# A change to a kernel

A Trainium2 kernel in raw Bass. Each change is traced through the code before it is run; then its result is given, and at the end why.

## The inputs

The reference program's inputs, by name, type and shape:

~~~text
x: float32 [96, 1024]
src: int32 [3168]
dst: int32 [3168]
edge_type_5: int32 [3168]
L0_gnn_edge_type_weights: float32 [4]
L0_gnn_wq: float32 [1024, 1024]
L0_gnn_bq: float32 [1024]
L0_gnn_wk: float32 [1024, 1024]
L0_gnn_bk: float32 [1024]
L0_gnn_wv: float32 [1024, 1024]
L0_gnn_bv: float32 [1024]
L0_gnn_wiq: float32 [1024, 1024]
L0_gnn_biq: float32 [1024]
L0_gnn_wik: float32 [1024, 1024]
L0_gnn_bik: float32 [1024]
L0_gnn_wiv: float32 [1024, 1024]
L0_gnn_biv: float32 [1024]
L0_gnn_wo: float32 [1024, 1024]
L0_gnn_bo: float32 [1024]
L0_ffn_gate_w: float32 [8, 1024]
L0_ffn_w1: float32 [8, 4096, 1024]
L0_ffn_w2: float32 [8, 1024, 4096]
~~~

## The kernel

This version passes the check below. Parts that the changes do not touch are left out, as marked.

~~~python
from contextlib import ExitStack
import numpy as np
import concourse.bass as bass
from concourse import mybir
F32 = mybir.dt.float32
F16 = mybir.dt.float16
I32 = mybir.dt.int32
ALU = mybir.AluOpType
ACT = mybir.ActivationFunctionType
AX = mybir.AxisListType
P = 128
N = 96
D = 1024
KT = D // P
HEADS = 16
HD = D // HEADS
E = 8
F = 4 * D
EDGES = 3168
EC = EDGES // N
EG = 5
NG = -(-EC // EG)
HALF = 512
SLOTS = 32
OVER = (2 * N) // (SLOTS + 1)
JOBS = E + OVER + 1
# ... lines 27 to 77 stand in the diff
        xT = sb("xT", [P, KT, N])
        qvT = sb("qvT", [P, KT, N])
        koT = sb("koT", [P, KT, N])
        qk2T = sb("qk2T", [P, 2 * KT * N])
        q2Tv = qk2T[:, 0:KT * N].rearrange("p (k n) -> p k n", n=N)
        k2Tv = qk2T[:, KT * N:].rearrange("p (k n) -> p k n", n=N)
        v2 = qk2T[0:N, 0:D]
        attn = sb("attn", [P, HEADS * N])
        attnT = sb("attnT", [P, HEADS * N])
        attnv = attn[0:N, :].rearrange("p (h m) -> p h m", m=N)
        attnTv = attnT[0:N, :].rearrange("p (h m) -> p h m", m=N)
        h_s = qvT[:, :, :].rearrange("p k n -> p (k n)")[:, 0:HALF]
# ... lines 90 to 95 stand in the diff
        tri16 = sb("tri16", [N, N], F16)
        iota_i = sb("iota_i", [N, N], I32)
        iota_f = sb("iota_f", [N, N])
        iota16 = sb("iota16", [N, N], F16)
        code_i = sb("code_i", [N, EC], I32)
# ... lines 101 to 103 left out
        cols16 = sb("cols16", [N, 3, EC], F16)
        ec = sb("ec", [N, 6, EC])
        kv16 = sb("kv16", [N, EC], F16)
# ... lines 107 to 111 left out
        colb = sb("colb", [P, 5, KT])
        gate_w = sb("gate_w", [P, KT, E])
        stat = sb("stat", [N, 2, 6])
        mv = sb("mv", [N, 2])
        std = sb("std", [N, 1])
# ... lines 117 to 126 stand in the diff
        table = sb("table", [1, 1 + OVER], I32)
        bank = [ctx.enter_context(nc.psum_tensor(f"bank{b}", [P, HALF], F32)) for b in range(8)]
        ps_h, ps_t, ps_y, ps_o = bank[0], bank[1], bank[2:4], bank[4:6]
        def quarter(b, rows=P, n=4):
# ... lines 131 to 142 stand in the diff
        pool_step = sem("pool_step")
        dve_step = sem("dve_step")
        act_step = sem("act_step")
        rows_read = sem("rows_read")
        var_ready, std_ready = sem("var_ready"), sem("std_ready")
# ... lines 148 to 154 stand in the diff
        proj_read = sem("proj_read")
        score_done, score_sub, score_exp = sem("score_done"), sem("score_sub"), sem("score_exp")
        probs_ready, probsT_done, probsT_ready = sem("probs_ready"), sem("probsT_done"), sem("probsT_ready")
        v2_done, v2_ready = sem("v2_done"), sem("v2_ready")
        pv_done, oT_ready = sem("pv_done"), sem("oT_ready")
# ... lines 160 to 199 stand in the diff
                with sp_.Fori(E, jobs) as job:
# ... lines 201 to 210 stand in the diff
            pool.memset(ones[:, :], 1.0).then_inc(pool_step, 1)
            pool.memset(ident[:, :], 1.0).then_inc(pool_step, 1)
            pool.memset(pair16[:, :], 1.0).then_inc(pool_step, 1)
            pool.iota(iota_i[:, :], [[1, N]], base=0, channel_multiplier=0).then_inc(pool_step, 1)
            pool.iota(code_i[:, :], [[SHIFT, EC]], base=0, channel_multiplier=0).then_inc(pool_step, 1)
            pool.wait_ge(pool_step, 5)
            pool.affine_select(out=ident[:, :], in_=ident[:, :], compare_op=ALU.is_equal, fill=0.0, base=0,
                               pattern=[[1, P]], channel_multiplier=-1).then_inc(const_ready, 1)
            pool.affine_select(out=upper[:, :], in_=ones[:, :], compare_op=ALU.is_gt, fill=0.0, base=0,
                               pattern=[[1, N]], channel_multiplier=-1).then_inc(const_ready, 1)
            pool.memset(pair16[0:1, :], float(N)).then_inc(const_ready, 1)
            pool.tensor_copy(iota_f[:, :], iota_i[:, :]).then_inc(const_ready, 1)
# ... lines 223 to 232 stand in the diff
            act.dma_start(etw[:, :], etw_d.to_broadcast([N, 4])).then_inc(etw_in, 16)
            act.dma_start(colb[:, :, :], colb_d).then_inc(colb_in, 16)
            act.dma_start(gate_w[:, :, :], gate_d).then_inc(gate_in, 16)
            act.dma_start(x2[:, :], bo_d.to_broadcast([N, D])).then_inc(bo_in, 16)
# ... lines 237 to 246 stand in the diff
            nc.scalar.activation(sp[:, 2, :], sp[:, 1, :], ACT.Ln, bias=1.0).then_inc(etw_ln, 1)
            act.wait_ge(colb_in, 16)
            banks = {Q: (2, 3), K: (4, 5), Q2: (6, 7), V: (2, 3), K2: (4, 5)}
# ... lines 250 to 262 stand in the diff
                nc.scalar.activation(s, s, ACT.Exp).then_inc(score_exp, 1)
            for b in range(4):
                act.wait_ge(probsT_done, b + 1)
                nc.scalar.copy(attnTv[:, 4 * b:4 * b + 4, :], quarter(bank[(0, 1, 6, 7)[b]], N)).then_inc(probsT_ready, 1)
# ... lines 267 to 292 stand in the diff
            def step(ins):
                count[0] += 1
                return ins.then_inc(dve_step, 1)
            def steps_done():
                dve.wait_ge(dve_step, count[0])
            tt, ts, stt = nc.vector.tensor_tensor, nc.vector.tensor_scalar, nc.vector.scalar_tensor_tensor
            def layernorm(n, src, done):
                for h in range(2):
                    step(nc.vector.bn_stats(stat[:, h, :], src[:, h * HALF:(h + 1) * HALF]))
                steps_done()
                nc.vector.bn_aggr(mv[:, :], stat[:, :, :].rearrange("p a b -> p (a b)")).then_inc(var_ready, 1)
                dve.wait_ge(std_ready, n)
# ... lines 305 to 310 stand in the diff
            step(ts(sp[:, 3, :], etw[:, :], -1.0, None, ALU.mult))
            steps_done()
            step(tt(sp[:, 3, :], sp[:, 3, :], etw[:, :], ALU.max))
            steps_done()
            ts(sp[:, 0, :], sp[:, 3, :], -1.0, None, ALU.mult).then_inc(etw_abs, 1)
            dve.wait_ge(etw_abs, 1)
            step(ts(sp[:, 3, :], etw[:, :], 0.0, None, ALU.max))
            dve.wait_ge(rows_in, 16)
            nc.vector.tensor_copy(rows16, rows_i).then_inc(rows_ready, 1)
# ... lines 320 to 326 stand in the diff
            cell, cls, code, dup, keep, t8 = (ec[:, i, :] for i in range(6))
            step(stt(cell, cols[:, 0, :], float(N), cols[:, 1, :], ALU.mult, ALU.add))
            step(ts(cls, cols[:, 2, :], 0.0, 4.0, ALU.is_equal, ALU.mult))
            step(nc.vector.tensor_copy(t8, code_i[:, :]))
            steps_done()
            step(tt(cls, cls, cols[:, 2, :], ALU.add))
            for g in range(NG):
                a, n = g * EG, min(EG, EC - g * EG)
                dve.wait_ge(cell_done, g + 1)
                ins = tt(same[:, a:a + n, :], edge_bank(bank[g % 2], n),
# ... lines 337 to 344 stand in the diff
            step(nc.vector.tensor_reduce(dup, same, AX.X, ALU.max))
            step(tt(code, cls, t8, ALU.add))
# ... lines 347 to 353 stand in the diff
            dve.wait_ge(etw_ln, 1)
            step(tt(etw[:, :], sp[:, 3, :], sp[:, 2, :], ALU.add))
            for g in range(NG):
                n = min(EG, EC - g * EG)
# ... lines 358 to 365 left out
                nc.vector.nop().then_inc(map_read, 1)
# ... lines 367 to 382 left out
            for b in range(4):
                s = attnv[:, 4 * b:4 * b + 4, :]
                dve.wait_ge(score_done, b + 1)
# ... lines 386 to 390 left out
                tt(s, s, smx[:, b, :, None].to_broadcast([N, 4, N]), ALU.subtract).then_inc(score_sub, 1)
            for b in range(4):
                s = attnv[:, 4 * b:4 * b + 4, :]
                dve.wait_ge(score_exp, b + 1)
                step(nc.vector.tensor_reduce(ssum[:, b, :], s, AX.X, ALU.add))
                steps_done()
                step(nc.vector.reciprocal(ssum[:, b, :], ssum[:, b, :]))
                steps_done()
# ... lines 399 to 438 stand in the diff
            step(nc.vector.reciprocal(r1[:, 5:6], r1[:, 4:5]))
            steps_done()
            step(tt(r1[:, 6:7], r1[:, 5:6], r1[:, 3:4], ALU.mult))
# ... lines 442 to 457 stand in the diff
                steps_done()
            step(tt(spare, start, extra, ALU.add))
# ... lines 460 to 554 stand in the diff
                    pe.nop().then_inc(gnn_used, 1)
            def transposes(src, dst_banks, rows_in, done):
                for b in range(2):
                    for t in range(4):
                        last = nc.tensor.transpose(bank[dst_banks[b]][:, P * t:P * t + rows_in],
                                                   src[:, P * (4 * b + t):P * (4 * b + t + 1)], ident[0:N, 0:N])
                    last.then_inc(done, 1)
            def map_groups(groups):
                for g in groups:
                    b = bank[(0, 1, 6, 7)[g % 4]]
                    if g >= 4:
                        pe.wait_ge(map_read, g - 3)
                    for t in range(g * EG, min(EC, g * EG + EG)):
                        c = (t - g * EG) * N
                        last = mm(b[0:N, c:c + N], src1h[:, t, :], dst1h[:, t, :], start=True, stop=True)
                    last.then_inc(map_done, 1)
            pe.wait_ge(const_ready, 6)
# ... lines 572 to 575 left out
            for g in range(NG):
                a, n = g * EG, min(EG, EC - g * EG)
                if g >= 2:
# ... lines 579 to 603 stand in the diff
                    h = 8 * (b // 2) + 2 * c + b % 2
                    r = slice(HD * (h % 2), HD * (h % 2) + HD)
                    last = mm(bank[(0, 1, 6, 7)[b]][0:N, P * c:P * c + N], q2Tv[r, h // 2, :], k2Tv[r, h // 2, :],
                              start=True, stop=True)
                last.then_inc(score_done, 1)
            project(V2, qvT, v2_done)
            for b in range(4):
                pe.wait_ge(probs_ready, b + 1)
                for c in range(4):
                    last = nc.tensor.transpose(bank[(0, 1, 6, 7)[b]][0:N, P * c:P * c + N], attnv[:, 4 * b + c, :],
                                               ident[0:N, 0:N])
                last.then_inc(probsT_done, 1)
            pe.wait_ge(v2_ready, 2)
            for half in range(2):
                for par in range(2):
                    b = 2 * half + par
                    pe.wait_ge(probsT_ready, b + 1)
                    for c in range(4):
                        h = 8 * half + 2 * c + par
                        last = mm(bank[4 + half][HD * par:HD * par + HD, P * c:P * c + N],
                                  v2[:, HD * h:HD * h + HD], attnTv[:, 4 * b + c, :], start=True, stop=True)
                last.then_inc(pv_done, 1)
# ... lines 626 to 628 left out
            for h in range(2):
                mm(ps_o[h][0:N, :], ident[0:N, 0:N], x2[:, h * HALF:(h + 1) * HALF], start=True, stop=False,
                   skip_group_check=True)
            pe.wait_ge(x3_ready, 1)
            transposes(xn, (0, 1), N, x3T_done)
            pe.wait_ge(x3T_ready, 2)
            pe.wait_ge(gate_in, 16)
            for k in range(KT):
# ... lines 637 to 710 stand in the diff
        "cols": edges.reshape(3, EC, N).transpose(2, 0, 1),
        "etw": g["edge_type_weights"].reshape(1, 4),
        "gnn_w": gnn,
        "colb": colb,
        "biv": g["biv"].reshape(1, D),
# ... lines 716 to 733 left out
~~~

## The check

Each version is built for the chip and then run in the instruction-level simulator with its race detector on. The run must end, and the outputs must be finite and agree with the reference within bounds. A version can fail by a data race, a semaphore race, a deadlock, NaN or inf, wrong values, a read of memory that it has not written, or a refusal by the build. The simulator fills memory that was never written with NaN and refuses most reads of bytes that still belong to an earlier tile.

## Change 1, to the kernel above

~~~diff
--- before.py
+++ after.py
@@ -27,51 +27,43 @@
 UNITS = 2
 UF = F // UNITS
 CT = UF // P // 4
-CHUNK = 4096
+CHUNK = 2048
 W1C = KT * UF // CHUNK
 W2C = (UF // P) * D // CHUNK
-RING = 8
-EXTRA = 2
-GSLOTS = RING + EXTRA
+RING = 16
+EXTRA = 4
+SLOTS_ALL = RING + EXTRA
 PER_JOB = UNITS * (W1C + W2C)
+AGAIN = PER_JOB - SLOTS_ALL
 EPS = 1e-5
 FAR = -1e30
 SCALE = 1.0 / 8.0
 SHIFT = 8
 assert EC * N == EDGES and W1C + W2C == RING and HD * HEADS == D and SCALE * SCALE * HD == 1.0
-assert UF == 4 * HALF and CT * 4 * P == UF and JOBS * SLOTS <= HALF
+assert UF == 4 * HALF and CT * 4 * P == UF and W1C == KT and W2C == 2 * CT and 0 < AGAIN <= RING
 Q, K, Q2, V, K2, V2, O = range(7)
-NGC = 14
+GC = 4
+CW = D // GC
+NGC = 7 * GC
 def gslot(g):
-    return (g + GSLOTS - 4) % GSLOTS
+    return (g - (NGC - SLOTS_ALL)) % SLOTS_ALL
+def first_slot(c):
+    return c % SLOTS_ALL
 def gnn_moe_kernel(nc, x_d, rows_d, cols_d, etw_d, gnn_w_d, colb_d, biv_d, bo_d, gate_d, w1_d, w2_d, out_d):
     with ExitStack() as ctx:
         def sb(name, shape, dt=F32):
             return ctx.enter_context(nc.sbuf_tensor(name, shape, dt))
         def sem(name):
             return ctx.enter_context(nc.semaphore(name))
-        ring = sb("ring", [P, GSLOTS * CHUNK])
+        ring = sb("ring", [P, SLOTS_ALL * CHUNK])
         def slot(s, n=1):
             return ring[:, s * CHUNK:(s + n) * CHUNK]
-        rows_i = slot(3)[0:2, 0:EDGES].bitcast(I32)
-        early = slot(4, 2).bitcast(F16)
+        rows_i = slot(6, 2)[0:2, 0:EDGES].bitcast(I32)
+        early = slot(8, 4).bitcast(F16)
         rows16 = early[0:2, 0:EDGES]
         same = early[0:N, EDGES:2 * EDGES].rearrange("p (t j) -> p t j", j=N)
         src1h = early[0:N, 2 * EDGES:3 * EDGES].rearrange("p (t j) -> p t j", j=N)
         dst1h = early[0:N, 3 * EDGES:4 * EDGES].rearrange("p (t j) -> p t j", j=N)
-        late = slot(RING, EXTRA)
-        o0 = KT * JOBS * SLOTS
-        o1 = o0 + JOBS * N
-        o2 = o1 + JOBS * P
-        o3 = o2 + JOBS * SLOTS
-        o4 = o3 + KT * SLOTS
-        xg_all = late[:, 0:o0].rearrange("p (k j s) -> p k j s", k=KT, s=SLOTS)
-        sc_all = late[:, o0:o1].rearrange("p (j n) -> p j n", n=N)
-        selg = late[0:N, o1:o2].rearrange("p (j c s) -> p j c s", j=JOBS, s=SLOTS)
-        sel = late[0:N, o2:o3].rearrange("p (j s) -> p j s", s=SLOTS)
-        xg = late[:, o3:o4].rearrange("p (k s) -> p k s", s=SLOTS)
-        sc = late[:, o4:o4 + N]
-        assert o4 + N <= EXTRA * CHUNK
         x = sb("x", [N, D])
         xn = sb("xn", [N, D])
         x2 = sb("x2", [N, D])
@@ -90,6 +82,11 @@
         h_T = koT[:, :, :].rearrange("p k n -> p (k n)")[:, 0:HALF]
         y_s = attn[:, 0:D]
         out_s = attnT[0:N, 0:D]
+        xg = attn[:, D:D + 256].rearrange("p (k s) -> p k s", s=SLOTS)
+        ov = attn[0:N, D + 256:D + 256 + 4 * OVER * E].rearrange("p (i k e) -> p i k e", i=4, e=E)
+        pair = attnT[0:N, D:D + 2 * E * E].rearrange("p (i e f) -> p i e f", i=2, f=E)
+        sel = attnT[0:N, D + 256:D + 256 + N]
+        selg = attnT[0:N, D + 384:D + 512].rearrange("p (c s) -> p c s", s=SLOTS)
         ident = sb("ident", [P, P])
         upper = sb("upper", [N, N])
         ones = sb("ones", [N, N])
@@ -117,10 +114,12 @@
         rstd = sb("rstd", [N, 1])
         smx = sb("smx", [N, 4, 4])
         ssum = sb("ssum", [N, 4, 4])
+        warm = sb("warm", [1, 1])
         rt = sb("rt", [N, 16, E])
         r1 = sb("r1", [N, 16])
-        ov = sb("ov", [N, 4, OVER, E])
         kk = sb("kk", [N, OVER, E])
+        sc = sb("sc", [P, N])
+        lower_i = sb("lower_i", [N, E, E], I32)
         jp = sb("jp", [N, JOBS])
         jg = sb("jg", [N, JOBS])
         ot = sb("ot", [N, 3, OVER])
@@ -131,12 +130,15 @@
             return b[0:rows, :].rearrange("p (q c) -> p q c", c=P)[:, 0:n, 0:N]
         def edge_bank(b, t):
             return b[0:N, 0:t * N].rearrange("p (t j) -> p t j", j=N)
-        def gather_bank(k):
-            return bank[(0, 1, 6, 7)[k % 4]][:, 0:JOBS * SLOTS].rearrange("p (j s) -> p j s", s=SLOTS)
+        gather_at = [(6, N * k) if k < 5 else (7, N * (k - 5)) for k in range(KT)]
+        def gathered(b, n):
+            return bank[b][:, 0:n * N].rearrange("p (k c) -> p k c", c=N)[:, :, 0:SLOTS]
+        ps_sc = bank[7][:, 384:384 + N]
+        assert 3 * N <= 384 and 5 * N <= HALF
         x_in, rows_in, cols_in, etw_in, colb_in, gate_in, biv_in, bo_in = (
             sem(s) for s in ("x_in", "rows_in", "cols_in", "etw_in", "colb_in", "gate_in", "biv_in", "bo_in"))
         gnn_in = [sem(f"gnn_in{g}") for g in range(NGC)]
-        ring_in = [sem(f"ring_in{s}") for s in range(RING)]
+        ring_in = [sem(f"ring_in{s}") for s in range(SLOTS_ALL)]
         gnn_used = sem("gnn_used")
         chunk_used = sem("chunk_used")
         const_ready = sem("const_ready")
@@ -148,7 +150,7 @@
         xn_ready, xT_done, xT_ready = sem("xn_ready"), sem("xT_done"), sem("xT_ready")
         rows_ready = sem("rows_ready")
         cell_done, same_done = sem("cell_done"), sem("same_done")
-        onehot_ready, kv_ready, code_ready = sem("onehot_ready"), sem("kv_ready"), sem("code_ready")
+        code_ready = sem("code_ready")
         map_done, map_read = sem("map_done"), sem("map_read")
         etw_exp, etw_ln = sem("etw_exp"), sem("etw_ln")
         etw_abs = sem("etw_abs")
@@ -160,40 +162,47 @@
         o_done, x2_ready = sem("o_done"), sem("x2_ready")
         x3_ready, x3T_done, x3T_ready = sem("x3_ready"), sem("x3T_done"), sem("x3T_ready")
         logit_done, gap_ready, gap_exp = sem("logit_done"), sem("gap_ready"), sem("gap_exp")
+        warm_ready = sem("warm_ready")
         chosen_ready, rank_done = sem("chosen_ready"), sem("rank_done")
-        sel_ready, gather_done, gather_read = sem("sel_ready"), sem("gather_done"), sem("gather_read")
-        selg_ready, sct_done, sct_read = sem("selg_ready"), sem("sct_done"), sem("sct_read")
+        sel_ready, selg_ready = sem("sel_ready"), sem("selg_ready")
+        gather_done, sct_done = sem("gather_done"), sem("sct_done")
         table_ready = sem("table_ready")
         xg_ready, sc_ready = sem("xg_ready"), sem("sc_ready")
         h_ready, hT_done, hT_ready = sem("h_ready"), sem("hT_done"), sem("hT_ready")
-        y_ready, scat_done = sem("y_ready"), sem("scat_done")
-        out_ready, stored = sem("out_ready"), sem("stored")
+        y_ready = [sem("y_ready0"), sem("y_ready1")]
+        scat_done = [sem("scat_done0"), sem("scat_done1")]
+        out_ready = [sem("out_ready0"), sem("out_ready1")]
+        stored = sem("stored")
         block = ctx.enter_context(nc.Block())
         @block.sync
         def _(sp_):
             sp_.dma_start(x[:, :], x_d).then_inc(x_in, 16)
             for g in range(NGC):
-                if gslot(g) == 3:
+                if gslot(g) == 6:
                     sp_.wait_ge(rows_read, 1)
-                if gslot(g) == 4:
+                if gslot(g) == 8:
                     sp_.wait_ge(map_done, NG)
-                if g >= GSLOTS:
-                    sp_.wait_ge(gnn_used, g - GSLOTS + 1)
+                if g >= SLOTS_ALL:
+                    sp_.wait_ge(gnn_used, g - SLOTS_ALL + 1)
                 sp_.dma_start(slot(gslot(g)), gnn_w_d[g]).then_inc(gnn_in[g], 16)
-            def expert_chunk(expert, c):
+            def expert_chunk(expert, c, s):
                 u, r = c // RING, c % RING
                 src = w1_d[expert, u, r] if r < W1C else w2_d[expert, u, r - W1C]
-                sp_.dma_start(slot(r), src).then_inc(ring_in[r], 16)
+                sp_.dma_start(slot(s), src).then_inc(ring_in[s], 16)
             for c in range(PER_JOB):
-                if c < RING:
-                    sp_.wait_ge(gnn_used, c + 5)
+                if c < SLOTS_ALL:
+                    sp_.wait_ge(gnn_used, NGC - SLOTS_ALL + c + 1)
                 else:
-                    sp_.wait_ge(chunk_used, c - RING + 1)
-                expert_chunk(0, c)
-            with sp_.Fori(1, E) as e:
+                    sp_.wait_ge(chunk_used, c - SLOTS_ALL + 1)
+                expert_chunk(0, c, first_slot(c))
+            for c in range(PER_JOB):
+                before = SLOTS_ALL + c if c < AGAIN else c if c < RING else PER_JOB + c - RING
+                sp_.wait_ge(chunk_used, before + 1)
+                expert_chunk(1, c, c % RING)
+            with sp_.Fori(2, E) as e:
                 for c in range(PER_JOB):
                     sp_.wait_ge(chunk_used, e * PER_JOB + (c - RING + 1))
-                    expert_chunk(e, c)
+                    expert_chunk(e, c, c % RING)
             sp_.wait_ge(table_ready, 1)
             jobs = sp_.value_load(table[0:1, 0:1], min_val=E, max_val=E + OVER)
             with sp_.If(jobs > E):
@@ -201,10 +210,11 @@
                     e = sp_.value_load(table[0:1, bass.ds(job - (E - 1), 1)], min_val=0, max_val=E - 1)
                     for c in range(PER_JOB):
                         sp_.wait_ge(chunk_used, job * PER_JOB + (c - RING + 1))
-                        expert_chunk(e, c)
-            sp_.wait_ge(out_ready, 2)
-            sp_.dma_start(out_d, out_s).then_inc(stored, 16)
-            sp_.wait_ge(stored, 16)
+                        expert_chunk(e, c, c % RING)
+            for d in range(2):
+                sp_.wait_ge(out_ready[d], 1)
+                sp_.dma_start(out_d[:, HALF * d:HALF * (d + 1)], out_s[:, HALF * d:HALF * (d + 1)]).then_inc(stored, 16)
+            sp_.wait_ge(stored, 32)
         @block.gpsimd
         def _(pool):
             pool.dma_start(cols_i[:, :, :], cols_d).then_inc(cols_in, 16)
@@ -223,10 +233,7 @@
             pool.tensor_copy(iota16[:, :], iota_i[:, :]).then_inc(const_ready, 1)
             pool.wait_ge(const_ready, 5)
             pool.tensor_copy(tri16[:, :], upper[:, :]).then_inc(const_ready, 1)
-            pool.wait_ge(onehot_ready, 2)
-            pool.wait_ge(kv_ready, 1)
-            pool.tensor_tensor(dst1h, dst1h, kv16[:, :, None].to_broadcast([N, EC, N]),
-                               ALU.mult).then_inc(code_ready, 1)
+            pool.iota(lower_i[:, :, :], [[1, E], [-1, E]], base=0, channel_multiplier=0).then_inc(const_ready, 1)
         @block.scalar
         def _(act):
             act.dma_start(rows_i, rows_d).then_inc(rows_in, 16)
@@ -237,10 +244,13 @@
             def root(n):
                 act.wait_ge(var_ready, n)
                 nc.scalar.activation(std[:, :], mv[:, 1:2], ACT.Sqrt, bias=EPS).then_inc(std_ready, 1)
+            act.wait_ge(warm_ready, 1)
+            nc.scalar.activation(warm[:, :], warm[:, :], ACT.Sqrt).then_inc(act_step, 1)
             root(1)
             for b in range(2):
                 act.wait_ge(xT_done, b + 1)
                 nc.scalar.copy(xT[:, 4 * b:4 * b + 4, :], quarter(bank[b])).then_inc(xT_ready, 1)
+            act.dma_start(xn[:, :], biv_d.to_broadcast([N, D])).then_inc(biv_in, 16)
             act.wait_ge(etw_abs, 1)
             nc.scalar.activation(sp[:, 1, :], sp[:, 0, :], ACT.Exp).then_inc(etw_exp, 1)
             act.wait_ge(etw_exp, 1)
@@ -250,13 +260,12 @@
             outs = {Q: qvT, K: koT, Q2: q2Tv, V: qvT, K2: k2Tv}
             for m in (Q, K, Q2, V, K2):
                 for h in range(2):
-                    act.wait_ge(gnn_used, 2 * m + h + 1)
-                    for t in range(4):
-                        last = nc.scalar.activation(outs[m][:, 4 * h + t, :], bank[banks[m][h]][:, P * t:P * t + N],
-                                                    ACT.Identity, bias=colb[:, m, 4 * h + t:4 * h + t + 1])
+                    act.wait_ge(gnn_used, GC * m + 2 * h + 2)
+                    for t in range(4 * h, 4 * h + 4):
+                        c = P * (t % 4)
+                        last = nc.scalar.activation(outs[m][:, t, :], bank[banks[m][t // 4]][:, c:c + N],
+                                                    ACT.Identity, bias=colb[:, m, t:t + 1])
                     last.then_inc(proj_read, 1)
-            act.wait_ge(score_done, 4)
-            act.dma_start(v2, biv_d.to_broadcast([N, D])).then_inc(biv_in, 16)
             for b in range(4):
                 act.wait_ge(score_sub, b + 1)
                 s = attnv[:, 4 * b:4 * b + 4, :]
@@ -267,26 +276,28 @@
             for b in range(2):
                 act.wait_ge(pv_done, b + 1)
                 nc.scalar.copy(koT[:, 4 * b:4 * b + 4, :], quarter(bank[4 + b])).then_inc(oT_ready, 1)
+            nc.scalar.activation(warm[:, :], warm[:, :], ACT.Sqrt).then_inc(act_step, 1)
             root(2)
             act.wait_ge(x3T_done, 1)
             nc.scalar.copy(xT[:, 0:4, :], quarter(bank[0])).then_inc(x3T_ready, 1)
             act.wait_ge(gap_ready, 1)
             nc.scalar.activation(r1[:, 3:4], r1[:, 2:3], ACT.Exp).then_inc(gap_exp, 1)
-            for k in range(0, KT, 2):
-                act.wait_ge(gather_done, k + 1)
-                nc.scalar.copy(xg_all[:, k, :, :], gather_bank(k)).then_inc(gather_read, 1)
-            def unit(n):
-                act.wait_ge(chunk_used, n * RING + W1C)
-                nc.scalar.activation(h_s, ps_h[:, :], ACT.Relu).then_inc(h_ready, 1)
-                act.wait_ge(chunk_used, n * RING + RING)
-                nc.scalar.copy(y_s[:, 0:HALF], ps_y[0][:, :]).then_inc(y_ready, 1)
+            act.wait_ge(gather_done, 1)
+            nc.scalar.copy(xg[:, 0:5, :], gathered(6, 5)).then_inc(xg_ready, 1)
             act.wait_ge(table_ready, 1)
             jobs = act.value_load(table[0:1, 0:1], min_val=E, max_val=E + OVER)
             with act.Fori(0, jobs) as job:
                 for u in range(UNITS):
-                    unit(job * UNITS + u)
-            act.wait_ge(scat_done, jobs * UNITS)
-            nc.scalar.copy(out_s[:, 0:HALF], ps_o[0][0:N, :]).then_inc(out_ready, 1)
+                    n = job * UNITS + u
+                    act.wait_ge(chunk_used, n * RING + W1C)
+                    nc.scalar.activation(h_s, ps_h[:, :], ACT.Relu).then_inc(h_ready, 1)
+                    if u == UNITS - 1:
+                        act.wait_ge(gather_done, job + 2)
+                        nc.scalar.copy(xg[:, 0:5, :], gathered(6, 5)).then_inc(xg_ready, 1)
+                    act.wait_ge(chunk_used, n * RING + W1C + CT)
+                    nc.scalar.copy(y_s[:, 0:HALF], ps_y[0][:, :]).then_inc(y_ready[0], 1)
+            act.wait_ge(scat_done[0], jobs * UNITS)
+            nc.scalar.copy(out_s[:, 0:HALF], ps_o[0][0:N, :]).then_inc(out_ready[0], 1)
         @block.vector
         def _(dve):
             count = [0]
@@ -305,6 +316,7 @@
                 step(nc.vector.reciprocal(rstd[:, :], std[:, :]))
                 steps_done()
                 ts(xn[:, :], src[:, :], mv[:, 0:1], rstd[:, 0:1], ALU.subtract, ALU.mult).then_inc(done, 1)
+            nc.vector.memset(warm[:, :], 1.0).then_inc(warm_ready, 1)
             dve.wait_ge(x_in, 16)
             layernorm(1, x, xn_ready)
             dve.wait_ge(etw_in, 16)
@@ -320,7 +332,7 @@
             dve.wait_ge(cols_in, 16)
             step(nc.vector.tensor_copy(cols[:, :, :], cols_i[:, :, :]))
             step(nc.vector.tensor_copy(cols16[:, :, :], cols_i[:, :, :]))
-            dve.wait_ge(const_ready, 6)
+            dve.wait_ge(const_ready, 7)
             dve.wait_ge(rows_ready, 1)
             nc.vector.nop().then_inc(rows_read, 1)
             steps_done()
@@ -337,8 +349,8 @@
                          cell[:, a:a + n, None].to_broadcast([N, n, N]), ALU.is_equal)
                 ins.then_inc(same_done, 1)
             for one_hot, end in ((dst1h, 1), (src1h, 0)):
-                tt(one_hot, iota16[:, None, :].to_broadcast([N, EC, N]),
-                   cols16[:, end, :, None].to_broadcast([N, EC, N]), ALU.is_equal).then_inc(onehot_ready, 1)
+                step(tt(one_hot, iota16[:, None, :].to_broadcast([N, EC, N]),
+                        cols16[:, end, :, None].to_broadcast([N, EC, N]), ALU.is_equal))
             dve.wait_ge(same_done, NG)
             step(tt(same, same, tri16[:, None, :].to_broadcast([N, EC, N]), ALU.mult))
             steps_done()
@@ -347,7 +359,9 @@
             steps_done()
             step(ts(keep, dup, -1.0, 1.0, ALU.mult, ALU.add))
             steps_done()
-            tt(kv16[:, :], code, keep, ALU.mult).then_inc(kv_ready, 1)
+            step(tt(kv16[:, :], code, keep, ALU.mult))
+            steps_done()
+            tt(dst1h, dst1h, kv16[:, :, None].to_broadcast([N, EC, N]), ALU.mult).then_inc(code_ready, 1)
             dve.wait_ge(bo_in, 16)
             step(tt(x[:, :], x[:, :], x2[:, :], ALU.add))
             steps_done()
@@ -399,40 +413,61 @@
                 tt(s, s, ssum[:, b, :, None].to_broadcast([N, 4, N]), ALU.mult).then_inc(probs_ready, 1)
             dve.wait_ge(biv_in, 16)
             for h in range(2):
-                dve.wait_ge(v2_done, h + 1)
+                dve.wait_ge(v2_done, 2 * h + 2)
                 half = slice(h * HALF, (h + 1) * HALF)
-                tt(v2[:, half], bank[2 + h][0:N, :], v2[:, half], ALU.add).then_inc(v2_ready, 1)
+                tt(v2[:, half], bank[2 + h][0:N, :], xn[:, half], ALU.add).then_inc(v2_ready, 1)
+            step(nc.vector.tensor_copy(kk[:, :, :], iota_f[:, 0:OVER, None].to_broadcast([N, OVER, E])))
+            step(nc.vector.tensor_single_scalar(lower_i[:, :, :], lower_i[:, :, :], 0, ALU.is_gt))
+            step(nc.vector.memset(rt[:, 10, 0:1], 0.0))
             for h in range(2):
-                dve.wait_ge(o_done, h + 1)
+                dve.wait_ge(o_done, 2 * h + 2)
                 half = slice(h * HALF, (h + 1) * HALF)
                 tt(x2[:, half], bank[2 + h][0:N, :], x[:, half], ALU.add).then_inc(x2_ready, 1)
             dve.wait_ge(x2_ready, 2)
+            dve.wait_ge(v2_ready, 2)
             layernorm(2, x2, x3_ready)
-            step(nc.vector.tensor_copy(kk[:, :, :], iota_f[:, 0:OVER, None].to_broadcast([N, OVER, E])))
-            step(ts(rt[:, 15, :], iota_f[:, 0:E], -1.0, float(E), ALU.mult, ALU.add))
             dve.wait_ge(x3T_done, 2)
             nc.vector.tensor_copy(xT[:, 4:8, :], quarter(bank[1])).then_inc(x3T_ready, 1)
-            lg, first, second, rest, pick, tmp, chosen, gates, rank1, spare, start, extra = (
+            lg, first, second, standing, tmp, rank1, chosen, gates, spare, extra, start, second_l = (
                 rt[:, i, :] for i in range(12))
-            order = rt[:, 15, :]
             dve.wait_ge(logit_done, 1)
             step(nc.vector.tensor_copy(lg, bank[6][0:N, 0:E]))
             steps_done()
-            def argmax(values, top, onehot):
-                step(nc.vector.tensor_reduce(top, values, AX.X, ALU.max))
-                steps_done()
-                step(stt(tmp, values, top, order, ALU.is_equal, ALU.mult))
-                steps_done()
-                step(nc.vector.tensor_reduce(r1[:, 8:9], tmp, AX.X, ALU.max))
-                steps_done()
-                step(ts(onehot, order, r1[:, 8:9], None, ALU.is_equal))
-                steps_done()
-            argmax(lg, r1[:, 0:1], first)
-            step(stt(rest, first, 2 * FAR, lg, ALU.mult, ALU.add))
-            steps_done()
-            argmax(rest, r1[:, 1:2], second)
+            square = [N, E, E]
+            step(tt(pair[:, 0, :, :], lg[:, None, :].to_broadcast(square), lg[:, :, None].to_broadcast(square),
+                    ALU.is_gt))
+            step(tt(pair[:, 1, :, :], lg[:, None, :].to_broadcast(square), lg[:, :, None].to_broadcast(square),
+                    ALU.is_ge))
+            steps_done()
+            step(nc.vector.copy_predicated(pair[:, 0, :, :], lower_i[:, :, :], pair[:, 1, :, :]))
+            steps_done()
+            step(nc.vector.tensor_reduce(standing, pair[:, 0, :, :], AX.X, ALU.add))
+            steps_done()
+            ts(chosen, standing, 2.0, None, ALU.is_lt).then_inc(chosen_ready, 1)
+            step(ts(first, standing, 0.0, None, ALU.is_equal))
+            step(ts(second, standing, 1.0, None, ALU.is_equal))
+            dve.wait_ge(rank_done, 1)
+            dve.wait_ge(chosen_ready, 1)
+            step(stt(rank1, bank[2][0:N, 0:E], 1.0, chosen, ALU.add, ALU.mult))
+            steps_done()
+            step(ts(jp[:, 0:E], rank1, -1.0, None, ALU.add))
+            steps_done()
+            def select(job):
+                return ts(sel, iota_f[:, :], jp[:, bass.ds(job, 1)], None, ALU.is_equal)
+            def select_gated(job):
+                return ts(selg, sel[:, None, 0:SLOTS].to_broadcast([N, 4, SLOTS]), jg[:, bass.ds(job, 1)],
+                          None, ALU.mult)
+            select(0).then_inc(sel_ready, 1)
+            step(ts(extra, bank[2][0:N, E:2 * E], float(SLOTS), None, ALU.is_gt))
+            step(ts(spare, bank[2][0:N, E:2 * E], float(2 * SLOTS), None, ALU.is_gt))
+            step(nc.vector.tensor_reduce(r1[:, 0:1], lg, AX.X, ALU.max))
+            step(tt(second_l, second, lg, ALU.mult))
+            steps_done()
+            step(nc.vector.tensor_reduce(r1[:, 1:2], second_l, AX.X, ALU.add))
+            steps_done()
             tt(r1[:, 2:3], r1[:, 1:2], r1[:, 0:1], ALU.subtract).then_inc(gap_ready, 1)
-            tt(chosen, first, second, ALU.add).then_inc(chosen_ready, 1)
+            dve.wait_ge(gather_done, 1)
+            nc.vector.tensor_copy(xg[:, 5:8, :], gathered(7, 3)).then_inc(xg_ready, 1)
             dve.wait_ge(gap_exp, 1)
             step(ts(r1[:, 4:5], r1[:, 3:4], 1.0, None, ALU.add))
             steps_done()
@@ -442,16 +477,12 @@
             step(ts(tmp, first, r1[:, 5:6], None, ALU.mult))
             steps_done()
             step(stt(gates, second, r1[:, 6:7], tmp, ALU.mult, ALU.add))
-            dve.wait_ge(rank_done, 1)
-            dve.wait_ge(chosen_ready, 1)
-            step(stt(rank1, bank[7][0:N, 0:E], 1.0, chosen, ALU.add, ALU.mult))
-            step(ts(extra, bank[7][0:N, E:2 * E], float(SLOTS), None, ALU.is_gt))
-            step(ts(spare, bank[7][0:N, E:2 * E], float(2 * SLOTS), None, ALU.is_gt))
-            steps_done()
+            step(nc.vector.memset(jg[:, E + OVER:], 0.0))
+            steps_done()
+            step(nc.vector.tensor_copy(jg[:, 0:E], gates))
+            steps_done()
+            select_gated(0).then_inc(selg_ready, 1)
             step(tt(extra, extra, spare, ALU.add))
-            step(ts(jp[:, 0:E], rank1, -1.0, None, ALU.add))
-            step(nc.vector.tensor_copy(jg[:, 0:E], gates))
-            step(nc.vector.memset(start[:, 0:1], 0.0))
             steps_done()
             for e in range(1, E):
                 step(tt(start[:, e:e + 1], start[:, e - 1:e], extra[:, e - 1:e], ALU.add))
@@ -460,95 +491,79 @@
             wide = [N, OVER, E]
             own, ge, val, vg = (ov[:, i, :, :] for i in range(4))
             step(tt(ge, kk[:, :, :], start[:, None, :].to_broadcast(wide), ALU.is_ge))
+            step(tt(val, start[:, None, :].to_broadcast(wide), kk[:, :, :], ALU.subtract))
             steps_done()
             step(tt(own, kk[:, :, :], spare[:, None, :].to_broadcast(wide), ALU.is_lt))
             steps_done()
             step(tt(own, own, ge, ALU.mult))
-            step(tt(val, start[:, None, :].to_broadcast(wide), kk[:, :, :], ALU.subtract))
-            steps_done()
             step(ts(val, val, float(SLOTS), -float(SLOTS), ALU.mult, ALU.add))
             steps_done()
             step(tt(val, val, rank1[:, None, :].to_broadcast(wide), ALU.add))
+            step(tt(vg, own, gates[:, None, :].to_broadcast(wide), ALU.mult))
             steps_done()
             step(tt(val, val, own, ALU.mult))
-            step(tt(vg, own, gates[:, None, :].to_broadcast(wide), ALU.mult))
             steps_done()
             step(nc.vector.tensor_reduce(ot[:, 0, :], val, AX.X, ALU.add))
             step(nc.vector.tensor_reduce(jg[:, E:E + OVER], vg, AX.X, ALU.add))
             step(nc.vector.memset(jp[:, E + OVER:], -1.0))
-            step(nc.vector.memset(jg[:, E + OVER:], 0.0))
-            steps_done()
-            step(ts(jp[:, E:E + OVER], ot[:, 0, :], -1.0, None, ALU.add))
-            steps_done()
-            tt(sel, iota_f[:, None, 0:SLOTS].to_broadcast([N, JOBS, SLOTS]),
-               jp[:, :, None].to_broadcast([N, JOBS, SLOTS]), ALU.is_equal).then_inc(sel_ready, 1)
-            step(tt(tmp, iota_f[:, 0:E], iota_f[:, 0:E], ALU.bypass))
             step(nc.vector.tensor_copy(ge, iota_f[:, None, 0:E].to_broadcast(wide)))
             step(nc.vector.tensor_reduce(r1[:, 9:10], extra, AX.X, ALU.add))
             steps_done()
+            step(ts(jp[:, E:E + OVER], ot[:, 0, :], -1.0, None, ALU.add))
             step(tt(ge, ge, own, ALU.mult))
+            step(ts(r1[:, 10:11], r1[:, 9:10], float(E), None, ALU.add))
             steps_done()
             step(nc.vector.tensor_reduce(ot[:, 1, :], ge, AX.X, ALU.add))
-            step(ts(r1[:, 10:11], r1[:, 9:10], float(E), None, ALU.add))
-            steps_done()
             step(nc.vector.tensor_copy(table[0:1, 0:1], r1[0:1, 10:11]))
-            step(nc.vector.tensor_copy(table[0:1, 1:1 + OVER], ot[0:1, 1, :]))
-            steps_done()
-            nc.vector.nop().then_inc(table_ready, 1)
+            steps_done()
+            nc.vector.tensor_copy(table[0:1, 1:1 + OVER], ot[0:1, 1, :]).then_inc(table_ready, 1)
+            dve.wait_ge(sct_done, 1)
+            nc.vector.tensor_copy(sc[:, :], ps_sc).then_inc(sc_ready, 1)
             dve.wait_ge(table_ready, 1)
-            for k in range(1, KT, 2):
-                dve.wait_ge(gather_done, k + 1)
-                nc.vector.tensor_copy(xg_all[:, k, :, :], gather_bank(k)).then_inc(gather_read, 1)
-            dve.wait_ge(gather_read, KT)
-            nc.vector.tensor_copy(xg, xg_all[:, :, 0, :]).then_inc(xg_ready, 1)
-            dve.wait_ge(sel_ready, 1)
-            step(tt(sel, sel, jg[:, :, None].to_broadcast([N, JOBS, SLOTS]), ALU.mult))
-            steps_done()
-            tt(selg, sel[:, :, None, :].to_broadcast([N, JOBS, 4, SLOTS]),
-               sel[:, :, None, :].to_broadcast([N, JOBS, 4, SLOTS]), ALU.max).then_inc(selg_ready, 1)
-            for q in range(0, JOBS, 4):
-                n = min(4, JOBS - q)
-                dve.wait_ge(sct_done, q // 4 + 1)
-                nc.vector.tensor_copy(sc_all[:, q:q + n, :], quarter(bank[(6, 7)[q // 4 % 2]], P, n)).then_inc(sct_read, 1)
-            dve.wait_ge(sct_read, -(-JOBS // 4))
-            nc.vector.tensor_copy(sc, sc_all[:, 0, :]).then_inc(sc_ready, 1)
-            def job_steps(job):
+            jobs = dve.value_load(table[0:1, 0:1], min_val=E, max_val=E + OVER)
+            with dve.Fori(0, jobs) as job:
                 for u in range(UNITS):
                     n = job * UNITS + u
                     dve.wait_ge(hT_done, n + 1)
                     nc.vector.tensor_copy(h_T, ps_t[:, :]).then_inc(hT_ready, 1)
-                    if u == UNITS - 1:
-                        nc.vector.tensor_copy(xg, xg_all[:, :, bass.ds(job + 1, 1), :]).then_inc(xg_ready, 1)
+                    if u == 0:
+                        dve.wait_ge(sct_done, job + 1)
+                        select(job + 1).then_inc(sel_ready, 1)
+                        dve.wait_ge(sel_ready, job + 2)
+                        select_gated(job + 1).then_inc(selg_ready, 1)
+                    else:
+                        dve.wait_ge(gather_done, job + 2)
+                        nc.vector.tensor_copy(xg[:, 5:8, :], gathered(7, 3)).then_inc(xg_ready, 1)
                     dve.wait_ge(chunk_used, n * RING + RING)
-                    nc.vector.tensor_copy(y_s[:, HALF:D], ps_y[1][:, :]).then_inc(y_ready, 1)
-                dve.wait_ge(scat_done, job * UNITS + UNITS)
-                nc.vector.tensor_copy(sc, sc_all[:, bass.ds(job + 1, 1), :]).then_inc(sc_ready, 1)
-            jobs = dve.value_load(table[0:1, 0:1], min_val=E, max_val=E + OVER)
-            with dve.Fori(0, jobs) as job:
-                job_steps(job)
-            dve.wait_ge(scat_done, jobs * UNITS)
-            nc.vector.tensor_copy(out_s[:, HALF:D], ps_o[1][0:N, :]).then_inc(out_ready, 1)
+                    nc.vector.tensor_copy(y_s[:, HALF:D], ps_y[1][:, :]).then_inc(y_ready[1], 1)
+                for d in range(2):
+                    dve.wait_ge(scat_done[d], job * UNITS + UNITS)
+                dve.wait_ge(sct_done, job + 2)
+                nc.vector.tensor_copy(sc[:, :], ps_sc).then_inc(sc_ready, 1)
+            dve.wait_ge(scat_done[1], jobs * UNITS)
+            nc.vector.tensor_copy(out_s[:, HALF:D], ps_o[1][0:N, :]).then_inc(out_ready[1], 1)
         @block.tensor
         def _(pe):
             mm = nc.tensor.matmul
             def chunk_tile(g, k):
                 return slot(gslot(g)).rearrange("p (k n) -> p k n", k=KT)[:, k, :]
             def project_T(m, actT, out_banks):
-                for h in range(2):
-                    g = 2 * m + h
+                for h in range(GC):
+                    g = GC * m + h
                     pe.wait_ge(gnn_in[g], 16)
-                    for t in range(4):
+                    for t in range(2):
+                        c = P * (2 * (h % 2) + t)
                         for k in range(KT):
-                            last = mm(bank[out_banks[h]][:, P * t:P * t + N], chunk_tile(g, k)[:, P * t:P * t + P],
+                            last = mm(bank[out_banks[h // 2]][:, c:c + N], chunk_tile(g, k)[:, P * t:P * t + P],
                                       actT[:, k, :], start=(k == 0), stop=(k == KT - 1))
                     last.then_inc(gnn_used, 1)
-                    yield h
             def project(m, actT, done):
-                for h in range(2):
-                    g = 2 * m + h
+                for h in range(GC):
+                    g = GC * m + h
                     pe.wait_ge(gnn_in[g], 16)
+                    c = CW * (h % 2)
                     for k in range(KT):
-                        last = mm(bank[2 + h][0:N, :], actT[:, k, :], chunk_tile(g, k), start=(k == 0),
+                        last = mm(bank[2 + h // 2][0:N, c:c + CW], actT[:, k, :], chunk_tile(g, k), start=(k == 0),
                                   stop=(k == KT - 1))
                     last.then_inc(done, 1)
                     pe.wait_ge(done, h + 1)
@@ -579,25 +594,17 @@
                     pe.wait_ge(same_done, g - 1)
                 mm(bank[g % 2][0:N, 0:n * N], pair16[:, :], rows16[:, a * N:(a + n) * N], start=True,
                    stop=True).then_inc(cell_done, 1)
-            for _h in project_T(Q, xT, (2, 3)):
-                pass
+            project_T(Q, xT, (2, 3))
+            project_T(K, xT, (4, 5))
             pe.wait_ge(same_done, NG)
-            for h in project_T(K, xT, (4, 5)):
-                if h == 0:
-                    pe.wait_ge(code_ready, 1)
-                    pe.wait_ge(onehot_ready, 2)
-                    map_groups(range(4))
-                else:
-                    map_groups(range(4, NG))
+            pe.wait_ge(code_ready, 1)
+            map_groups(range(NG))
+            pe.wait_ge(proj_read, 2)
             pe.wait_ge(map_read, NG)
-            pe.wait_ge(proj_read, 2)
-            for _h in project_T(Q2, qvT, (6, 7)):
-                pass
-            for _h in project_T(V, xT, (2, 3)):
-                pass
+            project_T(Q2, qvT, (6, 7))
+            project_T(V, xT, (2, 3))
             pe.wait_ge(proj_read, 4)
-            for _h in project_T(K2, koT, (4, 5)):
-                pass
+            project_T(K2, koT, (4, 5))
             pe.wait_ge(proj_read, 10)
             for b in range(4):
                 for c in range(4):
@@ -637,74 +644,79 @@
                 last = mm(bank[6][0:N, 0:E], xT[:, k, :], gate_w[:, k, :], start=(k == 0), stop=(k == KT - 1))
             last.then_inc(logit_done, 1)
             pe.wait_ge(chosen_ready, 1)
-            mm(bank[7][0:N, 0:E], upper[:, :], rt[:, 6, :], start=True, stop=True)
-            mm(bank[7][0:N, E:2 * E], ones[:, :], rt[:, 6, :], start=True, stop=True).then_inc(rank_done, 1)
+            mm(bank[2][0:N, 0:E], upper[:, :], rt[:, 6, :], start=True, stop=True)
+            mm(bank[2][0:N, E:2 * E], ones[:, :], rt[:, 6, :], start=True, stop=True).then_inc(rank_done, 1)
+            def gather():
+                for k in range(KT):
+                    b, c = gather_at[k]
+                    last = mm(bank[b][:, c:c + N], xn[:, k * P:(k + 1) * P], sel, start=True, stop=True)
+                last.then_inc(gather_done, 1)
+            def scatter_matrix():
+                mm(ps_sc, selg.rearrange("p c s -> p (c s)"), ident[0:N, 0:N], start=True,
+                   stop=True).then_inc(sct_done, 1)
+            def unit(job, u, slots, landed, between=()):
+                n = job * UNITS + u
+                if u == 0:
+                    pe.wait_ge(xg_ready, job * 2 + 2)
+                for k in range(W1C):
+                    pe.wait_ge(ring_in[slots[k]], landed[k])
+                    w = slot(slots[k])
+                    for j in range(4):
+                        last = mm(ps_h[SLOTS * j:SLOTS * (j + 1), :], xg[:, k, :], w[:, HALF * j:HALF * (j + 1)],
+                                  start=(k == 0), stop=(k == W1C - 1))
+                    last.then_inc(chunk_used, 1)
+                if u == 0 and isinstance(job, int):
+                    pe.wait_ge(selg_ready, 1)
+                    scatter_matrix()
+                pe.wait_ge(h_ready, n + 1)
+                for c in range(CT):
+                    last = nc.tensor.transpose(ps_t[:, P * c:P * c + P], h_s[:, P * c:P * c + P], ident[:, :])
+                last.then_inc(hT_done, 1)
+                if u == UNITS - 1:
+                    pe.wait_ge(selg_ready, job + 2)
+                    pe.wait_ge(sc_ready, job + 1)
+                    scatter_matrix()
+                    pe.wait_ge(sel_ready, job + 2)
+                    gather()
+                pe.wait_ge(hT_ready, n + 1)
+                def scatter(d):
+                    pe.wait_ge(y_ready[d], n + 1)
+                    mm(ps_o[d][0:N, :], sc[:, :], y_s[:, HALF * d:HALF * (d + 1)], start=False, stop=False,
+                       skip_group_check=True).then_inc(scat_done[d], 1)
+                for i in range(W2C):
+                    d, c = i // CT, i % CT
+                    pe.wait_ge(ring_in[slots[W1C + i]], landed[W1C + i])
+                    w = slot(slots[W1C + i]).rearrange("p (j d) -> p j d", d=HALF)
+                    for j in range(4):
+                        last = mm(ps_y[d][SLOTS * j:SLOTS * (j + 1), :], h_T[:, P * c + SLOTS * j:P * c + SLOTS * (j + 1)],
+                                  w[:, j, :], start=(c == 0), stop=(c == CT - 1))
+                    last.then_inc(chunk_used, 1)
+                    if i == CT + 1:
+                        if u == 0:
+                            pe.wait_ge(sc_ready, job + 1)
+                        scatter(0)
+                scatter(1)
             pe.wait_ge(sel_ready, 1)
-            for k in range(KT):
-                if k >= 4:
-                    pe.wait_ge(gather_read, k)
-                mm(bank[(0, 1, 6, 7)[k % 4]][:, 0:JOBS * SLOTS], xn[:, k * P:(k + 1) * P],
-                   sel.rearrange("p j s -> p (j s)"), start=True, stop=True).then_inc(gather_done, 1)
-            pe.wait_ge(gather_read, KT)
-            pe.wait_ge(selg_ready, 1)
-            for q in range(0, JOBS, 4):
-                if q >= 8:
-                    pe.wait_ge(sct_read, q // 4 - 1)
-                for j in range(q, min(JOBS, q + 4)):
-                    last = mm(bank[(6, 7)[q // 4 % 2]][:, P * (j - q):P * (j - q) + N],
-                              selg[:, j, :, :].rearrange("p c s -> p (c s)"), ident[0:N, 0:N], start=True, stop=True)
-                last.then_inc(sct_done, 1)
-            def job_products(job):
+            gather()
+            for u in range(UNITS):
+                order = range(RING * u, RING * (u + 1))
+                unit(0, u, [first_slot(c) for c in order], [16 * (c // SLOTS_ALL + 1) for c in order])
+            pe.wait_ge(table_ready, 1)
+            jobs = pe.value_load(table[0:1, 0:1], min_val=E, max_val=E + OVER)
+            with pe.Fori(1, jobs) as job:
                 for u in range(UNITS):
                     n = job * UNITS + u
-                    landed = n * 16 + 16
-                    if u == 0:
-                        pe.wait_ge(xg_ready, job + 1)
-                    for c in range(W1C):
-                        pe.wait_ge(ring_in[c], landed)
-                        w = slot(c).rearrange("p (k f) -> p k f", f=UF)
-                        ks = KT // W1C
-                        for k in range(ks):
-                            for j in range(4):
-                                last = mm(ps_h[SLOTS * j:SLOTS * (j + 1), :], xg[:, ks * c + k, :],
-                                          w[:, k, HALF * j:HALF * (j + 1)], start=(c == 0 and k == 0),
-                                          stop=(c == W1C - 1 and k == ks - 1))
-                        last.then_inc(chunk_used, 1)
-                    pe.wait_ge(h_ready, n + 1)
-                    for c in range(CT):
-                        last = nc.tensor.transpose(ps_t[:, P * c:P * c + P], h_s[:, P * c:P * c + P], ident[:, :])
-                    last.then_inc(hT_done, 1)
-                    pe.wait_ge(hT_ready, n + 1)
-                    for c in range(W2C):
-                        pe.wait_ge(ring_in[W1C + c], landed)
-                        w = slot(W1C + c).rearrange("p (j d) -> p j d", d=D)
-                        for d in range(2):
-                            for j in range(4):
-                                last = mm(ps_y[d][SLOTS * j:SLOTS * (j + 1), :],
-                                          h_T[:, P * c + SLOTS * j:P * c + SLOTS * (j + 1)],
-                                          w[:, j, HALF * d:HALF * (d + 1)], start=(c == 0), stop=(c == W2C - 1))
-                        last.then_inc(chunk_used, 1)
-                    pe.wait_ge(y_ready, n * 2 + 2)
-                    if u == 0:
-                        pe.wait_ge(sc_ready, job + 1)
-                    for d in range(2):
-                        last = mm(ps_o[d][0:N, :], sc, y_s[:, HALF * d:HALF * (d + 1)], start=False, stop=False,
-                                  skip_group_check=True)
-                    last.then_inc(scat_done, 1)
-            pe.wait_ge(table_ready, 1)
-            jobs = pe.value_load(table[0:1, 0:1], min_val=E, max_val=E + OVER)
-            with pe.Fori(0, jobs) as job:
-                job_products(job)
+                    unit(job, u, range(RING), [n * 16 + (16 if c < AGAIN else 0) for c in range(RING)])
 def _col_layout(w):
-    return w.T.reshape(KT, P, 2, HALF).transpose(2, 1, 0, 3).reshape(2, P, CHUNK)
+    return w.T.reshape(KT, P, GC, CW).transpose(2, 1, 0, 3).reshape(GC, P, CHUNK)
 def _layout(a):
     w = {k: np.asarray(v) for k, v in a.items()}
     g = {k[7:]: v for k, v in w.items() if k.startswith("L0_gnn_")}
     gnn = np.concatenate([_col_layout(g[k]) for k in ("wq", "wk", "wiq", "wv", "wik", "wiv", "wo")])
     colb = np.stack([g[k] for k in ("bq", "bk", "biq", "bv", "bik")]).reshape(5, KT, P).transpose(2, 0, 1)
     edges = np.stack([w["src"], w["dst"], w["edge_type_5"]])
-    w1 = w["L0_ffn_w1"].reshape(E, UNITS, UF, W1C, KT // W1C, P).transpose(0, 1, 3, 5, 4, 2)
-    w2 = w["L0_ffn_w2"].reshape(E, D, UNITS, 4, CT, P).transpose(0, 2, 4, 5, 3, 1)
+    w1 = w["L0_ffn_w1"].reshape(E, UNITS, UF, KT, P).transpose(0, 1, 3, 4, 2)
+    w2 = w["L0_ffn_w2"].reshape(E, 2, HALF, UNITS, 4, CT, P).transpose(0, 3, 1, 5, 6, 4, 2)
     return {
         "x": w["x"],
         "rows": edges[0:2],
~~~

### Trace

1. The hunks in order.
- Constants: CHUNK 2048, RING 16, SLOTS_ALL 20, AGAIN 12, NGC 28; gslot and first_slot; `rows_i` at slots 6-7, `early` at slots 8-11; the `late` buffers go.
- xg, ov, pair, sel and selg become views of attn and attnT columns from D up.
- New warm, sc, lower_i; gather banks 6 and 7, ps_sc in bank 7; per-half y_ready, scat_done, out_ready.
- sync: new load waits and a peeled expert 1. Pool: lower_i replaces the dst1h product.
- scalar: warm, biv into xn, new job loop. vector: pairwise ranking, per-job select. tensor: quarter projections, peeled job 0, per-job gather.
- Host layouts.

2. Sizes. UF=2048, CT=4, W1C=8*2048/2048=8, W2C=16*1024/2048=8, RING=16, PER_JOB=32, AGAIN=12. The asserts hold. The ring falls from 10*4096 to 20*2048 elements, the same 160 KiB. `late` lay inside it; sc and lower_i add 384+256 bytes, and ov leaves. `rows_i` needs 3168 of 4096 words; early needs 4*3168=12672 halfwords of 4*4096=16384. JOBS = 8+5+1 = 14, as OVER=192//33=5.

3. GNN slots: gslot(g)=(g-8)%20, so g=0 gives 12, g=8 gives 0, g=14 gives 6, g=16 gives 8, g=20 gives 12 and g=27 gives 19. At g=14 the wait is rows_read; later loads into slot 7 follow on the same queue. At g=16, map_done>=NG covers slots 8-11. EC=33, NG=7. Does map_done cover every reader of early? The maps read src1h and dst1h last; code_ready follows the same and dup work on DVE, and rows16 is read by the cell matmuls, earlier on PE. It does. Does PE reach the maps first? It needs Q and K, g=0..7, loaded without those waits. No deadlock.

4. g>=20 waits gnn_used>=g-19; slot 12's earlier chunk is g=0. gnn_used counts chunks in order, so it closes, provided project increments gnn_used per chunk: its unchanged tail has `pe.wait_ge(done, h + 1)` and `pe.nop().then_inc(gnn_used, 1)`. done is now incremented GC times, reaching 4. DVE waits v2_done>=2 and 4, the same for o_done.

5. Expert 0: c<20 waits gnn_used>=9+c. first_slot(c)=c holds GNN chunk g=c+8, whose use is count c+9. Exact. For c=20..31 the wait is chunk_used>=c-19, slot c-20, matching. Expert 1, c=0..11: slot c was last used by expert 0 chunk 20+c; before+1=21+c. Right. c=12..15: slot c was used by chunk c; wait c+1. c=16..31: slot c-16, expert 1's own chunk c-16, wait 32+c-16+1. `PER_JOB + c - RING` +1 is right. Job e: e*32+c-15, the previous use of the same slot. Right.

6. Landed counts. Slots 0-11 get two landings from expert 0, slots 12-15 one, slots 16-19 one. Job 0 unit 1: c=16..19 lands at 16, c=20..31 at 32. Job 1 unit 0, n=2: slot 0 is at its third landing, 48 = 2*16+16. Slot 12 is at its second, 32 = 2*16. Unit 1, n=3: 64 and 48. Right. In flight together? Each refill of a slot waits for the use of its predecessor, and that use waited for the landing, so no wait is met by mixed increments.

7. New Scalar DMA into xn for biv after xT_done>=2. xn is read by the x transposes, both finished. v2_ready adds bias from xn after biv_in. layernorm 2 writes xn after `dve.wait_ge(v2_ready, 2)`. Does layernorm 1 writing xn precede it? xT_done follows xn_ready. Closed. v2 itself is a qk2T view, written now only by DVE after v2_done>=2; project(V2) comes after the score matmuls on PE, in order, so q2T and k2T are read. Its waited increment comes from a later matmul; matmuls complete in order. Closed.

8. project_T now writes two tiles per quarter chunk. For h=0: c=0,128; h=1: c=256,384, same bank h//2. ACT waits gnn_used>=4m+2h+2: both quarters of the bank. With Q: 2, then 4. V as m=3 matches Q,K,Q2,V order: g=12..15. For Q2 the waits are proj_read 2 before qvT and map_read for banks 6,7. V writes banks 2,3 after Q's read, covered by proj_read>=2. K2 needs koT and banks 4,5: proj_read>=4. V output overwrites qvT, which Q2 reads: ACT waits gnn_used 14, after Q2. Closed.

9. Maps: g=0..3 in four banks, g>=4 waits map_read>=g-3. Banks 0 and 1 were last edge banks, guarded by same_done>=NG. Banks 6/7 were untouched before. DVE increments code_ready with the product; src1h steps were in `step` and steps_done before kv16 covers both one-hots. The keep and dup part is unchanged. Product issued after steps_done. Closed. lower_i iota bumps const_ready to 7, and PE's 6: could the iota satisfy PE's wait before tri16 finishes? PE waits `const_ready, 6` while seven increments can now exist. The seventh is Pool's iota right after tri16 with no wait between. The Trainium skill's GPSIMD page says an instruction completes when all eight cores are done, while a core starts the next when its share is finished; increments could be argued out of order. For PE the needed constants are ident, upper, ones, pair16: each incremented in the first five, and Pool waited for five before either. So at six, whichever last one fires, everything PE reads is complete. But whether a semaphore race is flagged turns on order: Pool's tri16 and iota increments come from one queue, in order. DVE waits 7, all.

10. xn's second write: layernorm 2's DVE write vs ACT's biv DMA: ordered by biv_in. x2_ready etc. kept.

11. attn and attnT overlays. attn has 1536 columns: xg 1024..1279, ov 1280..1439. attnT: pair 1024..1151, sel 1280..1375, selg 1408..1535. pair is written after logit_done, which follows the pv matmuls on PE, so attnT readers are done. attn's last reader is the probsT transposes, earlier. Does DVE see it? logit_done is PE's later increment. Closed. Partitions of xg run to 128; written whole. y_s uses columns 0..1023, out_s likewise. No overlap.

12. Ranking: pair0[i,e,f]=lg[f]>lg[e]; lower_i = e-f, then >0, so f<e takes is_ge. Predicated copy with int32 mask and F32 data of equal shapes; standing counts those ahead, ties to the lower index. chosen is rt row 6: list lg0, first1, second2, standing3, tmp4, rank1 5, chosen 6. Right. start is row 10 with column 0 zeroed earlier, before lg: not overwritten since. second_l row 11. Is the `lower_i` in-place integer compare exact? Small values. spare row 8, extra row 9; `step(tt(spare, start, extra, ALU.add))` ends spare. extra is summed in r1[:,9:10] later, still intact.

13. rank_done in bank 2: last reader is DVE's x2 add, before layernorm 2. Closed. DVE's read of bank 2 is between no PE writes.

14. gather: output `bank[b][:, c:c+N]` from xn and sel [96,96]; sel compares all 96 iota columns, but gathered reads only 32 per k. Bank 6: k 0..4, 480 columns; bank 7: k 5..7, 288, ps_sc 384..479. Bank 6 previously held logits, read before chosen. ACT reads bank 6, DVE bank 7. Bank 7 ordering: PE scatter_matrix in job 0 unit 0 writes bank 7 at 384 after selg_ready>=1. DVE's bank-7 xg read precedes the selg step on DVE, and xg_ready 2 was awaited too. Closed. DVE reads ps_sc after sct_done 1, before the next PE write: unit 1 waits sc_ready>=1. Closed. Then scatter_matrix and gather both write bank 7, and DVE reads xg at gather_done job+2, and ps_sc after scat_done. The next PE write to bank 7 is in the following job's unit 1 after sc_ready job+2. Closed.

15. Job loop waits. In unit u=0 DVE waits `sct_done, job+1` before select(job+1) rewrites sel and selg. sel's PE reader gather(job) was before scatter_matrix in job 0; for job 1, gather(1) came after sct 2. DVE at job 1 unit 0 waits hT_done for n=2, a PE increment after gather(1). Closed. selg reader of sct job+1 closed too. The gated select reads sel after sel_ready job+2. jg and jp written, steps_done'd before table_ready's final copies: jp overflow step precedes two later steps_done. Index job+1 is at most 13, within 14.

16. xg rewrite: in unit 1, ACT waits chunk_used n*16+8, then gather_done job+2. gather comes after unit 1's W1 matmuls, so xg is free. DVE the same. xg_ready 2*job+2: job 0 gives 2, job 1 gives 4. Could job 0's 2 be ACT twice? ACT's second follows chunk_used 24, past the wait. Closed. At PE's job-1 wait of 4, no third round is possible.

17. y_s and chunk_used. chunk_used n*16+W1C+CT=12 marks half 0's last chunk, i=3; bank ps_y[0] is read by ACT while PE writes ps_y[1]. scatter(0) at i=5. ACT overwriting y_s half 0 in the next unit: it waits chunk_used of the next unit, after scatter(0) on PE. PE writing ps_y[0] next unit: after y_ready[0]. sc rewritten on DVE after both scat_done; PE reads it with sc_ready job+1, unit 1 also same sc. h_s by ACT next unit: chunk_used n*16+8 follows the transposes; h_T by DVE waits hT_done, after all W2 matmuls of the previous unit. ps_h rewrite: h_ready awaited. ps_t rewrite: hT_ready awaited. Closed.

18. ps_o: bank 4,5 seeded by x2 ident matmuls with start True, stop False, then start False. Final copy ACT at scat_done[0]>=jobs*2. out_s is attnT columns 0..1023, not sel's. Stored waits 32 with two DMAs; the wait needs both.

19. table: table_ready's increment is on the copy of columns 1.. while column 0's step was steps_done'd. sync, act, pe load after. DVE itself waits.

20. warm: memset then ACT Sqrt in place; second warm activation in place follows the first with many semaphore hops between; is its own act_step awaited? Same-engine ACT write then read of warm without an awaited act_step. Root(1)'s std increments later on the in-order ACT, and std_ready leads to xn_ready and xT_done, which ACT waited; completion of a later instruction on a strict FIFO covers the first. act_step is awaited only in unprinted lines, if at all; line 246's neighbourhood may count it, which the printed lines do not decide.

21. W2 layout: [E, d, HALF, unit, j, CT, P] transposed to (E, unit, d, CT, P, j, HALF); i=d*4+c, rows j as h_T column P*c+32j: f = unit*2048+j*512+c*128+p, and h_s stacks j on partitions. Consistent. W1 (E,u,KT,P,UF) matches. _col_layout: (GC,P,KT,CW) matches chunk_tile.

22. Every followed access is closed. The riskiest new one is bank 7, shared by gather and ps_sc, closed by `pe.wait_ge(sc_ready, job + 1)`. The remaining doubt is the unprinted bookkeeping and the const_ready count of 6 against 7 increments. A pass is the forecast.

Verdict before the run: it passes the check (chance of passing: 71 in 100).

### Result

The version passed the check.

## Why change 1 passed

A near version failed with a data race:

~~~text
PsumBankConflict: PSUM bank conflict (core 0): PE WRITE(bank7) and the earlier DVE READ(bank7) both use PSUM bank 7, partitions 0-31, and nothing orders them: the earlier instruction is DVE instruction #111 and engine PE is only synchronized with DVE instructions through #109.
Prior Instruction I-1043 : DVE TensorScalarPtr out=[dt.float32@rt_set+64:[[128, 96], [1, 8]]] in=[dt.float32@bank7_set+8:[[512, 96], [1, 8]], 64] op0=AluOpType.is_gt reverse0=False op1=AluOpType.bypass reverse1=False apply_transpose=False is_tensor_scalar_addr=False is_scalar_tensor_tensor=False is_tensor_tensor_scan=False negate_second_output=False  update:S[dve_step]++1
[cut]
~~~

From that version to this one:

~~~diff
--- before.py
+++ after.py
@@ -449,5 +449,5 @@
             dve.wait_ge(rank_done, 1)
             dve.wait_ge(chosen_ready, 1)
-            step(stt(rank1, bank[7][0:N, 0:E], 1.0, chosen, ALU.add, ALU.mult))
+            step(stt(rank1, bank[2][0:N, 0:E], 1.0, chosen, ALU.add, ALU.mult))
             steps_done()
             step(ts(jp[:, 0:E], rank1, -1.0, None, ALU.add))
@@ -459,6 +459,6 @@
                           None, ALU.mult)
             select(0).then_inc(sel_ready, 1)
-            step(ts(extra, bank[7][0:N, E:2 * E], float(SLOTS), None, ALU.is_gt))
-            step(ts(spare, bank[7][0:N, E:2 * E], float(2 * SLOTS), None, ALU.is_gt))
+            step(ts(extra, bank[2][0:N, E:2 * E], float(SLOTS), None, ALU.is_gt))
+            step(ts(spare, bank[2][0:N, E:2 * E], float(2 * SLOTS), None, ALU.is_gt))
             step(nc.vector.tensor_reduce(r1[:, 0:1], lg, AX.X, ALU.max))
             step(tt(second_l, second, lg, ALU.mult))
@@ -645,6 +645,6 @@
             last.then_inc(logit_done, 1)
             pe.wait_ge(chosen_ready, 1)
-            mm(bank[7][0:N, 0:E], upper[:, :], rt[:, 6, :], start=True, stop=True)
-            mm(bank[7][0:N, E:2 * E], ones[:, :], rt[:, 6, :], start=True, stop=True).then_inc(rank_done, 1)
+            mm(bank[2][0:N, 0:E], upper[:, :], rt[:, 6, :], start=True, stop=True)
+            mm(bank[2][0:N, E:2 * E], ones[:, :], rt[:, 6, :], start=True, stop=True).then_inc(rank_done, 1)
             def gather():
                 for k in range(KT):
@@ -674,9 +674,9 @@
                 last.then_inc(hT_done, 1)
                 if u == UNITS - 1:
+                    pe.wait_ge(selg_ready, job + 2)
+                    pe.wait_ge(sc_ready, job + 1)
+                    scatter_matrix()
                     pe.wait_ge(sel_ready, job + 2)
-                    pe.wait_ge(sc_ready, job + 1)
                     gather()
-                    pe.wait_ge(selg_ready, job + 2)
-                    scatter_matrix()
                 pe.wait_ge(hT_ready, n + 1)
                 def scatter(d):
~~~

The place most likely to break is PSUM bank sharing around the first gather. PE starts it on `pe.wait_ge(sel_ready, 1)`, and `gather_at` puts k = 5, 6, 7 in bank 7. DVE raises `sel_ready` at `select(0)`, then still reads the token counts for `extra` and `spare`.

In the near version those counts were in bank 7. Its message names DVE #111: `is_gt`, 64, at bank7+8, which is `spare` with `float(2 * SLOTS)`. PE was synchronized only through #109, likely `select(0)`; the PE write is likely the first gather's. Here the counts are in `bank[2]`, which the gather does not touch. PE next writes bank 2 as `ps_y[0]`, after job 0's `pe.wait_ge(selg_ready, 1)`; DVE raises `selg_ready` after both count reads.

The last hunk also puts `scatter_matrix()` before `gather()`. DVE reads `gathered(7, 3)` only after `gather_done`, so both PE writes to bank 7 come first. The near order let the scatter matrix write bank 7 after `gather_done` had released that read; that conflict is not run. The next bank-7 write waits for `sc_ready`, raised after DVE's reads.

The rule that PE and DVE may not touch one bank and 32-partition quadrant unordered comes from the message, and the Trainium skill's PSUM page agrees.

On a chip. No chip run of this version is shown, and a pass in the simulator leaves that open.

The trace in hindsight. Step 14 decided it for bank 7: reads of `gathered(7, 3)` and `ps_sc` against the two PE writers.

Step 13 is false in "DVE's read of bank 2 is between no PE writes". The rank matmuls write bank 2 before it, and `ps_y` is `bank[2:4]`, so PE writes bank 2 again in job 0's second products. `xg_ready` 2 and then `selg_ready` 1 close it, and step 13 cites neither. The near version's message names one of these reads, that of `spare`, then in bank 7.

Step 2 is false in "falls": 10*4096 and 20*2048 are both 40960 elements.

Step 9 is false in counting `ones` among the first five `const_ready` increments: its memset increments `pool_step`, and Pool's `pool.wait_ge(pool_step, 5)` comes before any `const_ready` increment, so its conclusion stands.

Step 20 is false in saying that the printed lines do not decide whether line 246's neighbourhood awaits `act_step`: kernel and diff together print the whole Scalar block, and nothing in it waits on `act_step`. What was left was the doubt whether the checker accepts the two in-place writes of `warm` without that wait. The pass settles, for the checker, that doubt and step 9's count of 6 against 7 increments.

To carry over. When a PSUM bank gets a new writer released by a semaphore, list every read of that bank's old data, in the quadrants it writes, that the signalling engine still issues after that increment, and find the later wait that orders each before the write.
